# A change to a kernel

A Trainium2 kernel in raw Bass. Each change is traced through the code before it is run; then its result is given, and at the end why.

## The inputs

From the reference program:

~~~python
kernel_name = 'mk_adaln_ffn_d2_seqx_r8_b57a33'
~~~

The reference program's inputs, by name, type and shape:

~~~text
x: float32 [128, 32, 512]
cond_128: float32 [128, 128]
fside_S_0: float32 [32]
L0_cond_weight: float32 [32, 8, 9]
L0_cond_c_weight: float32 [32, 128]
L0_ffn_W_gate: float32 [512, 8]
L0_ffn_b_gate: float32 [8]
L0_ffn_W_e: float32 [8, 512, 512]
L0_ffn_b_e: float32 [8, 512]
L1_cond_W0: float32 [128, 128]
L1_cond_b0: float32 [128]
L1_cond_W1: float32 [128, 128]
L1_cond_b1: float32 [128]
L1_cond_W2: float32 [128, 8]
L1_cond_b2: float32 [8]
L1_cond_weight: float32 [8, 32, 32, 1]
L1_cond_bias_k: float32 [8, 32]
L1_ffn_qweight: int32 [64, 512]
L1_ffn_scales: float32 [512, 1]
L1_ffn_zeros: float32 [512, 1]
L1_ffn_bias: float32 [512]
~~~

## The kernel

This version passes the check below. Parts that the changes do not touch are left out, as marked.

~~~python
from contextlib import ExitStack
import numpy as np
import concourse.bass as bass
from concourse import mybir
F32 = mybir.dt.float32
BF16 = mybir.dt.bfloat16
F32R = mybir.dt.float32r
I32 = mybir.dt.int32
U32 = mybir.dt.uint32
ALU = mybir.AluOpType
ACT = mybir.ActivationFunctionType
AX = mybir.AxisListType
P = 128
N, C, L = 128, 32, 512
SUB = P // C
NG = N // SUB
TAPS, PAD, CG = 9, 4, 8
PH = L // P
B = 32
MH = P // B
SHIFTS = 3
KW = TAPS + 2 * (PH - 1)
E = 8
REGION = P + N * C
NT = (2 * N * C - E) // P + E
SURE = 2 * N * C // P
U = 4
XR = 4
FR = 8
DEPTH = 3
DR = 8
LK = L + 2
NO_PAIR = 1 << 20
EARLY = 8
AHEAD = 4
PRIMED = 4
BLOCKS = N * C // P
RS = B + 2
RK = 2 * B + 6
def live(i, n):
    return not isinstance(i, int) or 0 <= i < n
def wait(eng, sem, value):
    if not isinstance(value, int) or value > 0:
        eng.wait_ge(sem, value)
def stepped(eng, step, first, lo, hi, last):
    assert (hi - lo) % U == 0 and lo % U == 0
    for i in range(first, lo):
        step(i, i % U)
    with eng.Fori(0, (hi - lo) // U) as k:
        base = k * U + lo
        for j in range(U):
            step(base + j, j)
    for i in range(hi, last):
        step(i, i % U)
def unrolled(step, first, last):
    for i in range(first, last):
        step(i, i % U)
def ring_count(i, j, ring):
    return (i - j % ring) * (16 // ring) + 16
def build_program(nc, x, cond, fside, conv_w, ctx_w, w_gate, b_gate, w_e, b_e,
                  w0, b0, w1, b1, w2, b2, mix_w, mix_b, qweight, scales, zeros, bias, out):
    ctx = ExitStack()
    with ctx:
        def sb(name, shape, dt=F32):
            return ctx.enter_context(nc.sbuf_tensor(name, shape, dt))
        def sem(name):
            return ctx.enter_context(nc.semaphore(name))
        def dram(name, shape):
            return nc.dram_tensor(name, shape, F32, kind="Internal").ap()
        lists_d = dram("lists_d", (E * REGION, LK))
        pairs_d = dram("pairs_d", (2 * N * C, L))
        ctx_d = dram("ctx_d", (N, C))
        mixb_d = dram("mixb_d", (2, N, C))
        mix_d = dram("mix_d", (N, C, C))
        x_g = x.rearrange("(g s) c l -> g (s c) l", s=SUB)
        x_sub = x.rearrange("(g s) c l -> g c s l", s=SUB)
        out_g = out.rearrange("(g s) c l -> g (s c) l", s=SUB)
        pairs_g = pairs_d.rearrange("(g p k) n -> g p k n", p=P, k=2)
        we = sb("we", [P, E, PH, L])
        be_bc = sb("be_bc", [P, E, L])
        rows_r = sb("rows_r", [P, N * C], F32R)
        ctx_bc = rows_r[:, :].bitcast(F32)
        token_rows = rows_r[0:RK, :]
        mix_bd = sb("mix_bd", [P, NG, P])
        wq = sb("wq", [P, 4, L], F32R)
# ... lines 86 to 89 left out
        x_quad = [xt[i * C:(i + 1) * C, :, :] for i in range(XR)]
# ... lines 91 to 93 left out
        hT = lT[:, 2:4, :]
# ... lines 95 to 100 left out
        before = sb("before", [P, P], BF16)
        ones = sb("ones", [P, P], BF16)
        wconv = sb("wconv", [P, SHIFTS, PH, C])
        wg = sb("wg", [P, PH, E + P])
        bg_bc = sb("bg_bc", [P, E])
# ... lines 106 to 109 left out
        logit = sb("logit", [P, E])
        partial = sb("partial", [P, E])
# ... lines 112 to 127 left out
        one_row = sb("one_row", [P, BLOCKS])
# ... lines 129 to 151 left out
        cond_sb = sb("cond_sb", [N, P])
        condT = sb("condT", [P, N])
        cw_sb = sb("cw_sb", [C, P])
        cwT = sb("cwT", [P, C])
        fs_bc = sb("fs_bc", [P, C])
        ctx_sb = sb("ctx_sb", [N, C])
        w0_sb = sb("w0_sb", [P, P])
        w1_sb = sb("w1_sb", [P, P])
        w2_sb = sb("w2_sb", [P, E])
# ... lines 161 to 178 left out
        words = sb("words", [P, PH, L], I32)
        wsel = words[0:C, 1:4, :].bitcast(F32).rearrange("o a (b q i) -> o (a b) q i", q=PH, i=C)
        wfull = words[0:C, 0, 0:C * KW].bitcast(F32).rearrange("o (i k) -> o i k", k=KW)
        nib_shift = sb("nib_shift", [P, 1], I32)
        block_i = orow_list[:, 1, 0:BLOCKS * E].rearrange("p (j e) -> p j e", e=E)
        least_n = phases[:, 0, :, :].rearrange("p s l -> p (s l)")[:, 0:BLOCKS * E].rearrange("p (j e) -> p j e", e=E)
        pairs_first = words[:, :, :].bitcast(F32).rearrange("p (a k) n -> p a k n", k=2)
# ... lines 186 to 200 left out
        bank = [ctx.enter_context(nc.psum_tensor(f"bank{i}", [P, 512], F32)) for i in range(4)]
        ps_both = ctx.enter_context(nc.psum_tensor("bank45", [P, 2, 512], F32))
        bank += [ps_both[:, 0, :], ps_both[:, 1, :]]
        bank += [ctx.enter_context(nc.psum_tensor(f"bank{i}", [P, 512], F32)) for i in (6, 7)]
        ps_conv, ps_rank, ps_misc = bank[2:4], bank[6], bank[7]
# ... lines 206 to 211 left out
        consts = sem("consts")
# ... lines 213 to 215 left out
        wfull_zero = sem("wfull_zero")
        convw_in = sem("convw_in")
        cond_in = sem("cond_in")
        fs_in = sem("fs_in")
        gate_in = sem("gate_in")
        gate_ident = sem("gate_ident")
        partial_ready = sem("partial_ready")
        bg_in = sem("bg_in")
# ... lines 224 to 227 left out
        x_in = [sem(f"x_in{i}") for i in range(XR)]
# ... lines 229 to 232 left out
        condT_done = sem("condT_done")
        condT_ready = sem("condT_ready")
        ctx_mm = sem("ctx_mm")
        ctx_ready = sem("ctx_ready")
        ctx_out = sem("ctx_out")
        ctx_in = [sem(f"ctx_in{i}") for i in range(3)]
        deq = sem("deq")
        act_split = sem("act_split")
        dve_split = sem("dve_split")
        conv_done = sem("conv_done")
        hT_ready = sem("hT_ready")
        tok_done = sem("tok_done")
        tok_ready = sem("tok_ready")
        logit_ready = sem("logit_ready")
# ... lines 247 to 293 left out
        N_CONSTS = 16
        WARM_START = 8
        N_RANK = 10
        N_NIBBLES = N_RANK + 3 + 2 + 4 * 2
        N_DEQ = N_NIBBLES + 3 + 3 + 3
        CTX_FIRST = 2 * P
        CTX_PIECE = U * P
        zeros_t = orow_list[:, 0, :]
        lo1, hi1 = U, NG // 2
        mlp_first = NG - 2 * U
        snap = hi1
        counted = snap - 1
        N_EARLY = 19
        lo2, hi2 = 2 * U, NT // U * U - 2 * U
        block = ctx.enter_context(nc.Block())
        def filled_by(g):
            return EARLY + E * (g + 2)
        def y_of(g):
            return htok[:, g, :] if g < PRIMED else y_t[:, g % U, :]
        def pick_taps(copy, phases_of, taps_ready):
            for t in range(SHIFTS):
                for p in phases_of:
                    k0 = PH * t - p + PH - 1
                    ins = copy(wsel[:, t * PH + p, :, :], wfull[:, :, k0:k0 + PH].rearrange("o i q -> o q i"))
                ins.then_inc(taps_ready, 1)
        def split_phase(copy, q, jq, jb):
            return copy(phases[q * C:(q + 1) * C, jb, :, 1:P + 1],
                        x_quad[jq].rearrange("c s (l q) -> c q s l", q=PH)[:, q, :, :])
        @block.sync
        def _(sp):
            sp.dma_start(cond_sb[:, :], cond).then_inc(cond_in, 16)
            sp.dma_start(cw_sb[:, :], ctx_w).then_inc(cond_in, 16)
            sp.wait_ge(wfull_zero, 1)
            for s in range(C // CG):
                rows = slice(s * CG, (s + 1) * CG)
                sp.dma_start(wfull[rows, rows, PH - 1:PH - 1 + TAPS], conv_w[rows]).then_inc(convw_in, 16)
            for g in range(XR):
                sp.dma_start(x_quad[g], x_sub[g]).then_inc(x_in[g], 16)
            sp.wait_ge(ctx_ready, 1)
            sp.dma_start(ctx_d, ctx_sb[:, :]).then_inc(ctx_out, 16)
            sp.wait_ge(ctx_out, 16)
            ctx_row = ctx_d.rearrange("(a n) c -> a (n c)", a=1)
            for i, cols in enumerate((slice(0, CTX_FIRST), slice(CTX_FIRST, CTX_PIECE))):
                sp.dma_start(ctx_bc[:, cols], ctx_row[:, cols].to_broadcast((P, cols.stop - cols.start))).then_inc(ctx_in[i], 16)
            def load_we(e):
                return sp.dma_start(we[:, bass.ds(e, 1), :, :].rearrange("m a p n -> m (a p n)"),
                                    w_e[bass.ds(e, 1)].rearrange("a (m p) n -> m (a p n)", p=PH)).then_inc(we_in, 16)
            def zero_head(e):
                return sp.dma_start(lists_d[bass.ds(e * REGION, P), :], zeros_t).then_inc(head_out, 16)
            sp.wait_ge(consts, N_CONSTS)
            load_we(0)
            zero_head(0)
            with sp.Fori(0, NG // XR - 1) as k:
                cols = bass.ds(k * CTX_PIECE + CTX_PIECE, CTX_PIECE)
                for j in range(XR):
                    if j == 2:
                        sp.wait_ge(act_split, k * XR + 3)
                        sp.dma_start(ctx_bc[:, cols], ctx_row[:, cols].to_broadcast((P, CTX_PIECE))).then_inc(ctx_in[2], 16)
                    sp.wait_ge(act_split, k * XR + j + 1)
                    sp.wait_ge(dve_split, k * XR + j + 1)
                    sp.dma_start(x_quad[j], x_sub[bass.ds(k * XR + XR + j, 1)].rearrange("a c s l -> c (a s) l")).then_inc(x_in[j], 16)
                load_we(k + 1)
                zero_head(k + 1)
# ... lines 357 to 360 left out
            def list_step(s, j):
                a = s + U
                if live(a, NT):
# ... lines 364 to 374 left out
                    if isinstance(a, int) and a < XR:
                        sp.wait_ge(act_split, NG)
                        sp.wait_ge(dve_split, NG)
                    else:
# ... lines 379 to 391 left out
            def load_x(a):
                sp.dma_start(xt[:, a % XR, :], x_g[a]).then_inc(x3_in[a % XR], 16)
            def load_pairs(a):
                sp.dma_start(found[:, a % FR, :, :], pairs_g[a]).then_inc(pairs_in[a % FR], 16)
# ... lines 396 to 404 left out
            def row_step(g, j):
                sp.wait_ge(out_ready, g + 1)
                sp.dma_start(out_g[g], orow[:, j % 2, :]).then_inc(out_out[j % 2], 16)
                a = g + PRIMED + DEPTH
                if a < NG:
                    wait(sp, ya_ready, a - XR + 1)
                    load_x(a)
                    wait(sp, y_ready, a - FR + 1)
                    load_pairs(a)
# ... lines 414 to 455 left out
            def scatter_step(g, j):
                wait(pool, tok_ready, g + 1)
                wait(pool, key_ready, g + 1)
                wait(pool, rowi_ready, g + 1)
                pool.sem_inc(scatter_go, 1)
                for k in range(2):
                    pool.indirect_dma_start(lists_d, bass.IndirectOffsetOnAxis(ap=row_i[:, j, k:k + 1], axis=0),
                                            token_list[:, j, :], None, bounds_check=E * REGION - 1,
                                            oob_is_err=False).then_inc(scattered[j], 16)
# ... lines 465 to 482 left out
                        pool.dma_start(pairs_first[:, g % 2, :, :], pairs_g[g]).then_inc(first_in[g], 16)
        @block.scalar
        def _(act):
            act.dma_start(fs_bc[:, :], fside.rearrange("(a c) -> a c", a=1).to_broadcast((P, C))).then_inc(fs_in, 16)
            act.wait_ge(ident_ready, 2)
            act.copy(g0[:, 0:1], ident[:, 0:1])
            act.wait_ge(convw_in, 16 * (C // CG))
            pick_taps(act.copy, range(PH // 2, PH), act_taps)
            def step1(g, j):
                a = g + 2
                if live(a, NG):
                    ja = (j + 2) % U
                    wait(act, x_in[ja], ring_count(a, ja, XR))
                    wait(act, conv_done, a - 1)
                    for q in range(1, PH):
                        ins = split_phase(act.copy, q, ja, j % 2)
                    ins.then_inc(act_split, 1)
                b = g - 2
                if live(b, NG):
                    jb = (j - 2) % U
                    wait(act, expert_ready, b + 1)
                    act.copy(token_list[:, jb, L:LK],
                             expert_of[:, bass.ds(b, 1), 0:2].rearrange("p a k -> p (a k)")).then_inc(key_ready, 1)
                a = g - 1
                if live(a, NG):
                    ja = (j - 1) % U
                    wait(act, partial_ready, a + 1)
                    wait(act, scattered[ja], (a - ja) * (32 // U))
                    rows = htok[:, ja, :].rearrange("t (h b q l) -> t b q h l", h=MH, b=2, q=2)
                    for b in range(2):
                        ins = act.copy(rows[:, b, :, :, :],
                                       ps_both[:, b, 0:2 * (E + P)].rearrange("t (q n) -> t q n", q=2)[:, :, E:].rearrange("t q (h l) -> t q h l", h=MH))
                    ins.then_inc(tok_ready, 1)
                if isinstance(g, int) and g == -1:
                    act.dma_start(bg_bc[:, :], b_gate.rearrange("(a e) -> a e", a=1).to_broadcast((P, E))).then_inc(bg_in, 16)
                if isinstance(g, int) and hi1 + 2 <= g < hi1 + 6:
                    e = slice((g - hi1 - 2) * 2, (g - hi1 - 2) * 2 + 2)
                    act.dma_start(be_bc[:, e, :].rearrange("p e n -> p (e n)"),
                                  b_e[e].rearrange("(a e) n -> a (e n)", a=1).to_broadcast((P, 2 * L))).then_inc(be_in, 16)
                if isinstance(g, int) and g >= mlp_first:
                    if g == mlp_first:
                        act.wait_ge(mlp_in, 16 * 8)
                        act.wait_ge(mlp_mm, 1)
                        act.activation(g0[:, :], ps_misc[:, 0:N], ACT.Gelu, bias=b0_sb[:, 0:1]).then_inc(mlp_ev, 1)
                    if g == mlp_first + 1:
                        act.wait_ge(mlp_mm, 2)
                        act.activation(g1[:, :], ps_misc[:, 0:N], ACT.Gelu, bias=b1_sb[:, 0:1]).then_inc(mlp_ev, 1)
                    if g == mlp_first + 3:
                        act.wait_ge(mlp_ev, 5)
                        act.activation(att_x[:, :], att[:, :], ACT.Exp, accum_out=att_s[:, 0:1]).then_inc(mlp_ev, 1)
# ... lines 533 to 535 left out
            def step2(s, j):
                a = s
                if live(a, NT):
                    wait(act, sum_ready, a + 1)
                    wait(act, result_out[j], (a - j) * (16 // U))
                    act.activation(ring_b[:, j, :], ring_a[:, j % 2, :], ACT.Relu, scale=0.5).then_inc(result_ready, 1)
            def store_mix():
                act.wait_ge(mlp_ev, 11)
                act.wait_ge(mixb_split, 3)
                act.dma_start(mixb_d[0], mixb_hi[:, :].bitcast(F32)).then_inc(mix_out, 16)
                act.dma_start(mixb_d[1], mixb_lo[:, :].bitcast(F32)).then_inc(mix_out, 16)
                act.dma_start(mix_d, mix_sb[:, :, :]).then_inc(mix_out, 16)
            def load_mix_bias():
                act.wait_ge(mix_out, 48)
                act.wait_ge(mixb_one, 1)
                for half in range(2):
                    pair = 2 * B + 2 * half
                    act.dma_start(token_rows[pair:pair + 2, :].bitcast(F32),
                                  mixb_d[half:half + 1].rearrange("a n c -> a (n c)").to_broadcast((2, N * C))).then_inc(mix_in, 16)
            def load_mix(s):
                act.wait_ge(mixbd_zero, 1)
                rows = slice(s * C, (s + 1) * C)
                act.dma_start(mix_bd[rows, :, rows],
                              mix_d.rearrange("(g s) i o -> s i g o", s=SUB)[s]).then_inc(mix_in, 16)
# ... lines 560 to 576 left out
            def step3(g, j):
                if live(g, NG):
                    wait(act, terms_done, g + 1)
                    act.copy(token_rows[0:RS, g * P:(g + 1) * P], ps_terms[j % 2][0:RS, 0:P]).then_inc(thigh_ready, 1)
                a = g + 1
                if live(a, NG):
                    ja = (j + 1) % 2
                    wait(act, mixed_done, a + 1)
                    wait(act, lin_done, a - 1)
                    act.copy(high[:, ja, :], ps_mix[ja][:, :]).then_inc(high_ready, 1)
            stepped(act, step2, 28, 28, hi2, hi2)
            for s in range(hi2, NT):
# ... lines 589 to 595 left out
        def _(dve):
            def split_x(a, ja):
                wait(dve, x_in[ja], ring_count(a, ja, XR))
                wait(dve, conv_done, a - 1)
                split_phase(dve.tensor_copy, 0, ja, ja % 2).then_inc(dve_split, 1)
            dve.memset(wfull[:, :, :], 0.0).then_inc(wfull_zero, 1)
            dve.wait_ge(condT_done, 2)
            dve.tensor_copy(condT[:, :], ps_misc[:, 0:N]).then_inc(condT_ready, 1)
            dve.tensor_copy(cwT[:, :], ps_misc[:, N:N + C]).then_inc(condT_ready, 1)
            dve.wait_ge(ctx_mm, 1)
            dve.wait_ge(fs_in, 16)
            dve.tensor_tensor(ctx_sb[:, :], ps_misc[:, 0:C], fs_bc[:, :], ALU.add).then_inc(ctx_ready, 1)
            dve.wait_ge(convw_in, 16 * (C // CG))
            pick_taps(dve.tensor_copy, range(PH // 2), dve_taps)
            split_x(0, 0)
            for t in range(SHIFTS):
                dve.wait_ge(wT_done, t + 1)
                dve.tensor_copy(wconv[:, t, :, :].rearrange("k p o -> k (p o)"), ps_w[t][:, 0:P]).then_inc(wconv_ready, 1)
            deqs = [0]
            def deq_step(ins):
                deqs[0] += 1
                ins.then_inc(deq, 1)
                dve.wait_ge(deq, deqs[0])
            def odd_even():
                deq_step(dve.tensor_scalar(odd_i[:, :], lane_i[:, :], 1, None, ALU.bitwise_and))
                deq_step(dve.tensor_copy(odd[:, :], odd_i[:, :]))
                deq_step(dve.tensor_scalar(even[:, :], odd[:, :], -1.0, 1.0, ALU.mult, ALU.add))
            def nibble_shifts():
                dve.wait_ge(q_in, 16 * (8 + 3))
                deq_step(dve.tensor_scalar(nib_shift[:, :], lane_i[:, :], 7, None, ALU.bitwise_and))
                deq_step(dve.tensor_scalar(nib_shift[:, :], nib_shift[:, :], 2, None, ALU.logical_shift_left))
            def nibbles(first):
                nibble = orow[:, 1, :].bitcast(I32)
                for q in (first, first + 1):
                    deq_step(dve.tensor_scalar(nibble, words[:, q, :], nib_shift[:, 0:1], 15, ALU.logical_shift_right, ALU.bitwise_and))
                    deq_step(dve.tensor_copy(wq[:, q, :], nibble))
            def rank_masks():
                deq_step(dve.tensor_scalar(ones_r[:, :], zero_row[:, :], 1.0, None, ALU.add))
                deq_step(dve.tensor_scalar(cls_i[:, :], lane_i[:, :], 1, None, ALU.logical_shift_right))
                deq_step(dve.tensor_copy(cls_p[:, :], cls_i[:, :]))
                deq_step(dve.tensor_scalar(term[:, 3:4], cls_p[:, :], 0.0, -1.0, ALU.is_equal, ALU.mult))
                deq_step(dve.tensor_scalar(term[:, 0:1], cls_p[:, :], float(B // 2), -1.0, ALU.is_equal, ALU.mult))
                deq_step(dve.tensor_tensor(term[:, 0:1], term[:, 0:1], term[:, 3:4], ALU.add))
                deq_step(dve.tensor_scalar(term[:, 1:2], cls_p[:, :], float(B), None, ALU.is_equal))
                deq_step(dve.tensor_scalar(term[:, 3:4], cls_p[:, :], float(B + 1), None, ALU.is_equal))
                deq_step(dve.tensor_tensor(term[:, 1:2], term[:, 1:2], term[:, 3:4], ALU.add))
                deq_step(dve.tensor_scalar(term[:, 2:3], cls_p[:, :], float(B + 2), None, ALU.is_equal))
# ... lines 643 to 645 left out
            def rank_sums():
                dve.wait_ge(colsum_done, 1)
                deq_step(dve.tensor_tensor(full, ps_low[0][0:RK, :], scale_bc[0:RK, :], ALU.mult))
                deq_step(dve.scalar_tensor_tensor(full, zero_bc[0:RK, :], float(-L), full, ALU.mult, ALU.add))
                deq_step(dve.tensor_scalar(full, full, term[0:RK, 1:2], None, ALU.mult))
            def rank_rows():
                deq_step(dve.scalar_tensor_tensor(full, zero_bc[0:RK, :], term[0:RK, 0:1], full, ALU.mult, ALU.add))
                deq_step(dve.scalar_tensor_tensor(full, bias_bc[0:RK, :], term[0:RK, 2:3], full, ALU.mult, ALU.add))
                deq_step(dve.tensor_copy(full_high.bitcast(F32R), full))
            def rank_split():
                deq_step(dve.tensor_tensor(full_low, full, full_high, ALU.subtract))
                deq_step(dve.tensor_scalar(full, full_high, even[0:RK, 0:1], None, ALU.mult))
                deq_step(dve.scalar_tensor_tensor(terms_w[:, :], full_low, odd[0:RK, 0:1], full, ALU.mult, ALU.add))
            split_x(1, 1)
            dve.wait_ge(consts, N_CONSTS)
            dve.wait_ge(bg_in, 16)
            def mix_softmax(step):
                if step == 3:
                    dve.wait_ge(mlp_mm, 3)
                    dve.tensor_tensor(att_n[:, :], ps_misc[:, 0:E], b2_bc[:, :], ALU.add).then_inc(mlp_ev, 1)
                    dve.wait_ge(mlp_ev, 3)
                    dve.tensor_reduce(att_m[:, :], att_n[:, :], AX.X, ALU.max).then_inc(mlp_ev, 1)
                    dve.wait_ge(mlp_ev, 4)
                    dve.tensor_scalar(att[:, :], att_n[:, :], att_m[:, 0:1], None, ALU.subtract).then_inc(mlp_ev, 1)
                if step == 4:
                    dve.wait_ge(mlp_ev, 6)
                    dve.reciprocal(att_r[:, :], att_s[:, :]).then_inc(mlp_ev, 1)
                    dve.wait_ge(mlp_ev, 7)
                    dve.tensor_scalar(att_n[:, :], att_x[:, :], att_r[:, 0:1], None, ALU.mult).then_inc(mlp_ev, 1)
                if step == 5:
                    dve.wait_ge(mlp_mm, 4)
                    dve.tensor_copy(attT[:, :], ps_misc[0:E, 0:N]).then_inc(mlp_ev, 1)
            def step1(g, j):
                a, b = g - 1, g - 2
                ja, jb = (j - 1) % U, (j - 2) % U
                if isinstance(g, int) and g in (0, 2):
                    dve.wait_ge(ctx_in[g // 2], 16)
                elif j == 0 and live(g, NG):
                    wait(dve, ctx_in[2], g * (16 // U))
                if isinstance(g, int) and g >= mlp_first:
                    mix_softmax(g - mlp_first)
                if live(g, NG):
                    wait(dve, conv_done, g + 1)
                    wait(dve, tok_done, g - 1)
                    dve.tensor_tensor(hT[:, j % 2, :].rearrange("m (p s o) -> m s p o", p=PH, s=SUB),
                                      ps_conv[j % 2][:, :].rearrange("m (s p o) -> m s p o", s=SUB, p=PH),
                                      ctx_bc[:, bass.ds(g * P, P)].rearrange("m (s a o) -> m s a o", s=SUB, a=1).to_broadcast((P, SUB, PH, C)),
                                      ALU.add).then_inc(hT_ready, 1)
                if live(g + 2, NG):
                    split_x(g + 2, (j + 2) % U)
                if live(a, NG):
                    wait(dve, tok_done, a + 1)
                    dve.tensor_reduce(partial[:, :], ps_both[:, :, 0:2 * (E + P)].rearrange("t b (q n) -> t b q n", q=2)[:, :, :, 0:E].rearrange("t b q e -> t e b q"),
                                      AX.XY, ALU.add).then_inc(partial_ready, 1)
                if live(b, NG):
                    wait(dve, rank_done, b + 1)
                    wait(dve, base_ready, b)
                    dve.tensor_tensor(rank[:, :], ps_rank[:, 0:E], base[:, :], ALU.add).then_inc(rank_ready, 1)
                if live(a, NG):
                    wait(dve, partial_ready, a + 1)
                    dve.tensor_tensor(logit[:, :], partial[:, :], bg_bc[:, :], ALU.add).then_inc(logit_ready, 1)
                if live(a, NG):
                    wait(dve, logit_ready, a + 1)
                if live(b, NG):
                    wait(dve, rank_ready, b + 1)
                    dve.tensor_tensor(base[:, :], base[:, :], ps_rank[:, E:2 * E], ALU.add).then_inc(base_ready, 1)
                if live(a, NG):
                    dve.max(top[:, :], logit[:, :]).then_inc(top_ready, 1)
                    wait(dve, top_ready, a + 1)
                if live(b, NG):
                    for k in range(2):
                        dve.scalar_tensor_tensor(picked[:, k, :], iota_e[:, :], expert_of[:, bass.ds(b, 1), 1 + k:2 + k].rearrange("p a k -> p (a k)"),
                                                 rank[:, :], ALU.is_equal, ALU.mult,
                                                 accum_out=row_of[:, bass.ds(b, 1), k:k + 1].rearrange("p a k -> p (a k)")).then_inc(row_ready, 1)
                if live(a, NG):
                    dve.max_index(topi[:, :], top[:, :], logit[:, :]).then_inc(topi_ready, 1)
                if live(b, NG):
                    wait(dve, row_ready, 2 * b + 2)
                    wait(dve, scattered[jb], (b - jb) * (32 // U))
                    dve.tensor_scalar(row_i[:, jb, :], row_of[:, bass.ds(b, 1), :].rearrange("p a k -> p (a k)"), 0.0, None, ALU.add).then_inc(rowi_ready, 1)
                if live(a, NG):
                    wait(dve, topi_ready, a + 1)
                    dve.tensor_scalar(expert_of[:, bass.ds(a, 1), 1:3].rearrange("p a k -> p (a k)"), topi[:, 0:2], 0.0, None, ALU.add).then_inc(expert_ready, 1)
                    wait(dve, expert_ready, a + 1)
                    e1, e2 = (expert_of[:, bass.ds(a, 1), 1 + k:2 + k].rearrange("p a k -> p (a k)") for k in range(2))
                    dve.tensor_scalar(chosen1[:, :], iota_e[:, :], e1, None, ALU.is_equal).then_inc(chosen1_ready, 1)
                    wait(dve, chosen1_ready, a + 1)
                    wait(dve, rank_done, a - 3)
                    dve.scalar_tensor_tensor(chosen[:, ja, :], iota_e[:, :], e2, chosen1[:, :], ALU.is_equal, ALU.add).then_inc(chosen_ready, 1)
            n_early = [0]
            def early_op(*stage):
                for ins in stage:
                    ins.then_inc(early, 1)
                n_early[0] += len(stage)
            def early_wait():
                dve.wait_ge(early, n_early[0])
# ... lines 742 to 783 left out
            def step1_late(g, j):
                step1(g, j)
                if snap <= g <= snap + 10:
                    early_table(g - snap)
            def transpose_list(a, ja):
                wait(dve, list_in[ja], (a - ja) * (80 // XR) + 80)
                wait(dve, exp_done, a - AHEAD + 1)
                dve.transpose(lT[:, ja, :].rearrange("m (p h r) -> m h p r", p=PH, h=MH),
                              xt[:, ja, :].rearrange("r (h p l) -> r h p l", h=MH, p=PH)).then_inc(lT_ready, 1)
                wait(dve, result_out[ja], 16 * ((a - DR - ja) // U + 1))
                dve.scalar_tensor_tensor(pair_i[:, a % DR:a % DR + 1], keys[:, ja, 1:2], slot_expert[:, a:a + 1],
                                         keys[:, ja, 0:1], ALU.not_equal, ALU.add).then_inc(pair_ready, 1)
            def add_bias(s, j):
                if isinstance(s, int) and s < EARLY:
                    expert = dve.value_load(tab_early[0:1, 1, s:s + 1], min_val=0, max_val=E - 1)
                else:
                    expert = dve.value_load(tab[1:2, bass.ds(s - EARLY, 1)], min_val=0, max_val=E - 1)
                wait(dve, exp_done, s + 1)
                wait(dve, result_ready, s - 1)
                dve.tensor_tensor(ring_a[:, j % 2, :], ps_exp[j % 2][:, :],
                                  be_bc[:, bass.ds(expert, 1), :].rearrange("p a n -> p (a n)"), ALU.add).then_inc(sum_ready, 1)
# ... lines 805 to 823 left out
            def then(*stage):
                for ins in stage:
                    ins.then_inc(table, 1)
                n[0] += len(stage)
                dve.wait_ge(table, n[0])
# ... lines 829 to 857 left out
            def copy_mix(k):
                dve.wait_ge(mlp_mm, 5 + k)
                src = ps_kernels[k][:, :].rearrange("n (o i) -> n i o", i=C)
                dve.tensor_copy(mix_sb[:, :, k * 16:k * 16 + 16], src).then_inc(mlp_ev, 1)
            def split_mix_bias():
                dve.wait_ge(mlp_mm, 7)
                dve.tensor_copy(mixb_sb[:, :], ps_misc[:, 0:C]).then_inc(mixb_split, 1)
                dve.tensor_copy(mixb_hi[:, :], ps_misc[:, 0:C]).then_inc(mixb_split, 1)
                dve.wait_ge(mixb_split, 2)
                dve.tensor_tensor(mixb_lo[:, :], mixb_sb[:, :], mixb_hi[:, :].bitcast(F32), ALU.subtract).then_inc(mixb_split, 1)
# ... lines 868 to 875 left out
            def step2(s, j):
                if live(s + AHEAD - 2, NT):
                    transpose_list(s + AHEAD - 2, (j + AHEAD - 2) % U)
                if isinstance(s, int) and s in side_work:
                    side_work[s]()
                if live(s, NT):
                    add_bias(s, j)
# ... lines 883 to 911 left out
            def first_y(g):
                def add_pairs():
                    dve.wait_ge(x3_in[g % XR], 16)
                    dve.wait_ge(first_in[g], 16)
                    dve.tensor_tensor(htok[:, g, :], htok[:, g, :], pairs_first[:, g % 2, 0, :], ALU.add).then_inc(ya_ready, 1)
                    dve.wait_ge(ya_ready, g + 1)
                    dve.scalar_tensor_tensor(htok[:, g, :], htok[:, g, :], 1.0, pairs_first[:, g % 2, 1, :], ALU.mult, ALU.add,
                                             accum_out=ysum[:, g:g + 1]).then_inc(y_ready, 1)
                return add_pairs
            def first_low():
                dve.wait_ge(mix_in, 16 * (2 + SUB))
                step3(-1, U - 1)
            side_work = {6: split_mix_bias, 9: rank_masks, 10: odd_even, 11: nibble_shifts, 12: lambda: nibbles(0), 13: lambda: nibbles(2),
# ... lines 925 to 931 left out
        def _(pe):
            def warm_up(times):
                for _ in range(times):
                    pe.transpose(bank[0][:, 0:P], ident[:, :], ident[:, :])
            pe.wait_ge(ident_ready, 2)
            pe.wait_ge(cond_in, 32)
            pe.transpose(ps_misc[:, 0:N], cond_sb[:, :], ident[:, :]).then_inc(condT_done, 1)
            pe.transpose(ps_misc[:, N:N + C], cw_sb[:, :], ident[0:C, 0:C]).then_inc(condT_done, 1)
            pe.wait_ge(condT_ready, 2)
            pe.matmul(ps_misc[:, 0:C], condT[:, :], cwT[:, :], start=True, stop=True).then_inc(ctx_mm, 1)
            warm_up(WARM_START)
            for t in range(SHIFTS):
                pe.wait_ge(dve_taps, t + 1)
                pe.wait_ge(act_taps, t + 1)
                for p in range(PH):
                    mm = pe.transpose(ps_w[t][:, p * C:(p + 1) * C],
                                      wsel[:, t * PH + p, :, :].rearrange("o q i -> o (q i)"), ident[0:C, 0:C])
                mm.then_inc(wT_done, 1)
            warm_up(WARM_START)
            def mix_layers(step):
                if step == 0:
                    pe.wait_ge(mlp_in, 16 * 8)
                    pe.matmul(ps_misc[:, 0:N], w0_sb[:, :], condT[:, :], start=True, stop=True).then_inc(mlp_mm, 1)
                if step == 1:
                    pe.wait_ge(mlp_ev, 1)
                    pe.matmul(ps_misc[:, 0:N], w1_sb[:, :], g0[:, :], start=True, stop=True).then_inc(mlp_mm, 1)
                if step == 2:
                    pe.wait_ge(mlp_ev, 2)
                    pe.matmul(ps_misc[:, 0:E], g1[:, :], w2_sb[:, :], start=True, stop=True).then_inc(mlp_mm, 1)
                if step == 4:
                    pe.wait_ge(mlp_ev, 8)
                    pe.transpose(ps_misc[0:E, 0:N], att_n[:, :], ident[:, :]).then_inc(mlp_mm, 1)
                if step == NG + 1 - mlp_first:
                    pe.wait_ge(mlp_ev, 9)
                    for k in range(2):
                        pe.matmul(ps_kernels[k][:, :], attT[:, :], mixw_sb[:, k * 512:(k + 1) * 512], start=True, stop=True).then_inc(mlp_mm, 1)
                    pe.matmul(ps_misc[:, 0:C], attT[:, :], mixb_w[:, :], start=True, stop=True).then_inc(mlp_mm, 1)
            def count_ranks(a, ja):
                wait(pe, chosen_ready, a + 1)
                wait(pe, base_ready, a)
                pe.matmul(ps_rank[:, 0:E], before[:, :], chosen[:, ja, :], start=True, stop=True)
                pe.matmul(ps_rank[:, E:2 * E], ones[:, :], chosen[:, ja, :], start=True, stop=True).then_inc(rank_done, 1)
            def gate_and_rows(a, ja):
                wait(pe, hT_ready, a + 1)
                wait(pe, partial_ready, a)
                wait(pe, tok_ready, a)
                if isinstance(a, int) and a == 0:
                    pe.wait_ge(gate_in, 16)
                    pe.wait_ge(gate_ident, PH)
                    pe.wait_ge(consts, N_CONSTS)
                for p in range(PH):
                    cols = slice(p % 2 * (E + P), (p % 2 + 1) * (E + P))
                    mm = pe.matmul(ps_both[:, p // 2, cols], hT[:, ja % 2, p * P:(p + 1) * P], wg[:, p, :], start=True, stop=True)
                mm.then_inc(tok_done, 1)
            def step1(g, j):
                if live(g, NG):
                    wait(pe, act_split, g + 1)
                    wait(pe, dve_split, g + 1)
                    wait(pe, hT_ready, g - 1)
                    if isinstance(g, int) and g == 0:
                        pe.wait_ge(wconv_ready, SHIFTS)
                    for s in range(SUB):
                        for t in range(SHIFTS):
                            mm = pe.matmul(ps_conv[j % 2][:, s * P:(s + 1) * P], phases[:, j % 2, s, t:t + P],
                                           wconv[:, t, :, :].rearrange("k p o -> k (p o)"),
                                           start=(t == 0), stop=(t == SHIFTS - 1))
                    mm.then_inc(conv_done, 1)
                for_rank = (count_ranks, g - 2, (j - 2) % U)
                for_gate = (gate_and_rows, g - 1, (j - 1) % U)
                last = isinstance(g, int) and g == NG
                for part, a, ja in (for_gate, for_rank) if last else (for_rank, for_gate):
                    if live(a, NG):
                        part(a, ja)
                if isinstance(g, int) and g >= mlp_first:
                    mix_layers(g - mlp_first)
            stepped(pe, step1, 0, lo1, hi1, NG)
            def product(s, j):
                if isinstance(s, int) and s < EARLY:
                    expert = pe.value_load(tab_early[0:1, 1, s:s + 1], min_val=0, max_val=E - 1)
                else:
                    expert = pe.value_load(tab[1:2, bass.ds(s - EARLY, 1)], min_val=0, max_val=E - 1)
                wait(pe, lT_ready, s + 1)
                wait(pe, sum_ready, s - 1)
                for p in range(PH):
                    mm = pe.matmul(ps_exp[j % 2][:, :], lT[:, j, p * P:(p + 1) * P],
                                   we[:, bass.ds(expert, 1), p, :].rearrange("m a n -> m (a n)"),
                                   start=(p == 0), stop=(p == PH - 1))
                mm.then_inc(exp_done, 1)
            def step2(s, j):
                if isinstance(s, int) and s >= SURE:
# ... lines 1022 to 1051 left out
            def mix_group(a):
                wait(pe, y_ready, a + 1)
                wait(pe, low_ready, a - 1)
                for q in range(4):
                    mm = pe.matmul(ps_mix[a % 2][:, q * P:(q + 1) * P], y_of(a)[:, q * P:(q + 1) * P],
                                   mix_bd[:, a, :], start=True, stop=True)
                mm.then_inc(mixed_done, 1)
            def sum_terms(a):
                wait(pe, tlow_ready, a - 1)
                pe.matmul(ps_terms[a % 2][0:RS, 0:P], ysum[:, a % FR:a % FR + 1].to_broadcast((P, RS)),
                          mix_bd[:, a, :], start=True, stop=True).then_inc(terms_done, 1)
# ... lines 1063 to 1099 left out
_INS = ['x', 'cond_128', 'fside_S_0', 'L0_cond_weight', 'L0_cond_c_weight', 'L0_ffn_W_gate', 'L0_ffn_b_gate',
# ... lines 1101 to 1103 left out
def kernel(**inputs):
# ... lines 1105 to 1108 left out
    for name in _INS:
        a = np.ascontiguousarray(inputs[name])
        arrays[f"in_{name}"] = a
        args.append(nc.dram_tensor(f"in_{name}", a.shape, mybir.dt.from_np(a.dtype), kind="ExternalInput").ap())
    result = nc.dram_tensor("out", (N, C, L), F32, kind="ExternalOutput").ap()
# ... lines 1114 to 1117 left out
~~~

## The check

Each version is built for the chip and then run in the instruction-level simulator with its race detector on. The run must end, and the outputs must be finite and agree with the reference within bounds. A version can fail by a data race, a semaphore race, a deadlock, NaN or inf, wrong values, a read of memory that it has not written, or a refusal by the build. The simulator fills memory that was never written with NaN and refuses most reads of bytes that still belong to an earlier tile.

## Change 1, to the kernel above

~~~diff
--- before.py
+++ after.py
@@ -69,7 +69,6 @@
             return nc.dram_tensor(name, shape, F32, kind="Internal").ap()
         lists_d = dram("lists_d", (E * REGION, LK))
         pairs_d = dram("pairs_d", (2 * N * C, L))
-        ctx_d = dram("ctx_d", (N, C))
         mixb_d = dram("mixb_d", (2, N, C))
         mix_d = dram("mix_d", (N, C, C))
         x_g = x.rearrange("(g s) c l -> g (s c) l", s=SUB)
@@ -79,7 +78,6 @@
         we = sb("we", [P, E, PH, L])
         be_bc = sb("be_bc", [P, E, L])
         rows_r = sb("rows_r", [P, N * C], F32R)
-        ctx_bc = rows_r[:, :].bitcast(F32)
         token_rows = rows_r[0:RK, :]
         mix_bd = sb("mix_bd", [P, NG, P])
         wq = sb("wq", [P, 4, L], F32R)
@@ -152,9 +150,9 @@
         cond_sb = sb("cond_sb", [N, P])
         condT = sb("condT", [P, N])
         cw_sb = sb("cw_sb", [C, P])
-        cwT = sb("cwT", [P, C])
-        fs_bc = sb("fs_bc", [P, C])
-        ctx_sb = sb("ctx_sb", [N, C])
+        cwT = sb("cwT", [P, SUB, C])
+        fs_col = sb("fs_col", [P, 1])
+        ctx_col = sb("ctx_col", [P, NG])
         w0_sb = sb("w0_sb", [P, P])
         w1_sb = sb("w1_sb", [P, P])
         w2_sb = sb("w2_sb", [P, E])
@@ -179,6 +177,7 @@
         words = sb("words", [P, PH, L], I32)
         wsel = words[0:C, 1:4, :].bitcast(F32).rearrange("o a (b q i) -> o (a b) q i", q=PH, i=C)
         wfull = words[0:C, 0, 0:C * KW].bitcast(F32).rearrange("o (i k) -> o i k", k=KW)
+        gate_bias = words[:, 3, 0:NG * E].bitcast(F32).rearrange("p (g e) -> p g e", e=E)
         nib_shift = sb("nib_shift", [P, 1], I32)
         block_i = orow_list[:, 1, 0:BLOCKS * E].rearrange("p (j e) -> p j e", e=E)
         least_n = phases[:, 0, :, :].rearrange("p s l -> p (s l)")[:, 0:BLOCKS * E].rearrange("p (j e) -> p j e", e=E)
@@ -233,9 +232,9 @@
         condT_done = sem("condT_done")
         condT_ready = sem("condT_ready")
         ctx_mm = sem("ctx_mm")
+        gate_sum = sem("gate_sum")
         ctx_ready = sem("ctx_ready")
-        ctx_out = sem("ctx_out")
-        ctx_in = [sem(f"ctx_in{i}") for i in range(3)]
+        gbias_ready = sem("gbias_ready")
         deq = sem("deq")
         act_split = sem("act_split")
         dve_split = sem("dve_split")
@@ -296,8 +295,6 @@
         N_RANK = 10
         N_NIBBLES = N_RANK + 3 + 2 + 4 * 2
         N_DEQ = N_NIBBLES + 3 + 3 + 3
-        CTX_FIRST = 2 * P
-        CTX_PIECE = U * P
         zeros_t = orow_list[:, 0, :]
         lo1, hi1 = U, NG // 2
         mlp_first = NG - 2 * U
@@ -321,20 +318,17 @@
                         x_quad[jq].rearrange("c s (l q) -> c q s l", q=PH)[:, q, :, :])
         @block.sync
         def _(sp):
+            sp.dma_start(x_quad[0], x_sub[0]).then_inc(x_in[0], 16)
+            sp.wait_ge(wfull_zero, 1)
+            for s in range(2):
+                rows = slice(s * CG, (s + 1) * CG)
+                sp.dma_start(wfull[rows, rows, PH - 1:PH - 1 + TAPS], conv_w[rows]).then_inc(convw_in, 16)
             sp.dma_start(cond_sb[:, :], cond).then_inc(cond_in, 16)
             sp.dma_start(cw_sb[:, :], ctx_w).then_inc(cond_in, 16)
-            sp.wait_ge(wfull_zero, 1)
-            for s in range(C // CG):
-                rows = slice(s * CG, (s + 1) * CG)
-                sp.dma_start(wfull[rows, rows, PH - 1:PH - 1 + TAPS], conv_w[rows]).then_inc(convw_in, 16)
-            for g in range(XR):
+            for g in range(1, XR):
                 sp.dma_start(x_quad[g], x_sub[g]).then_inc(x_in[g], 16)
-            sp.wait_ge(ctx_ready, 1)
-            sp.dma_start(ctx_d, ctx_sb[:, :]).then_inc(ctx_out, 16)
-            sp.wait_ge(ctx_out, 16)
-            ctx_row = ctx_d.rearrange("(a n) c -> a (n c)", a=1)
-            for i, cols in enumerate((slice(0, CTX_FIRST), slice(CTX_FIRST, CTX_PIECE))):
-                sp.dma_start(ctx_bc[:, cols], ctx_row[:, cols].to_broadcast((P, cols.stop - cols.start))).then_inc(ctx_in[i], 16)
+            for s in range(SUB):
+                sp.dma_start(fs_col[s * C:(s + 1) * C, :], fside.rearrange("(c a) -> c a", a=1)).then_inc(fs_in, 16)
             def load_we(e):
                 return sp.dma_start(we[:, bass.ds(e, 1), :, :].rearrange("m a p n -> m (a p n)"),
                                     w_e[bass.ds(e, 1)].rearrange("a (m p) n -> m (a p n)", p=PH)).then_inc(we_in, 16)
@@ -344,11 +338,7 @@
             load_we(0)
             zero_head(0)
             with sp.Fori(0, NG // XR - 1) as k:
-                cols = bass.ds(k * CTX_PIECE + CTX_PIECE, CTX_PIECE)
                 for j in range(XR):
-                    if j == 2:
-                        sp.wait_ge(act_split, k * XR + 3)
-                        sp.dma_start(ctx_bc[:, cols], ctx_row[:, cols].to_broadcast((P, CTX_PIECE))).then_inc(ctx_in[2], 16)
                     sp.wait_ge(act_split, k * XR + j + 1)
                     sp.wait_ge(dve_split, k * XR + j + 1)
                     sp.dma_start(x_quad[j], x_sub[bass.ds(k * XR + XR + j, 1)].rearrange("a c s l -> c (a s) l")).then_inc(x_in[j], 16)
@@ -483,7 +473,11 @@
                         pool.dma_start(pairs_first[:, g % 2, :, :], pairs_g[g]).then_inc(first_in[g], 16)
         @block.scalar
         def _(act):
-            act.dma_start(fs_bc[:, :], fside.rearrange("(a c) -> a c", a=1).to_broadcast((P, C))).then_inc(fs_in, 16)
+            act.wait_ge(wfull_zero, 1)
+            for s in range(2, C // CG):
+                rows = slice(s * CG, (s + 1) * CG)
+                act.dma_start(wfull[rows, rows, PH - 1:PH - 1 + TAPS], conv_w[rows]).then_inc(convw_in, 16)
+            act.dma_start(bg_bc[:, :], b_gate.rearrange("(a e) -> a e", a=1).to_broadcast((P, E))).then_inc(bg_in, 16)
             act.wait_ge(ident_ready, 2)
             act.copy(g0[:, 0:1], ident[:, 0:1])
             act.wait_ge(convw_in, 16 * (C // CG))
@@ -508,13 +502,14 @@
                     ja = (j - 1) % U
                     wait(act, partial_ready, a + 1)
                     wait(act, scattered[ja], (a - ja) * (32 // U))
+                    if isinstance(g, int) and a == 0:
+                        act.wait_ge(ctx_ready, SUB)
                     rows = htok[:, ja, :].rearrange("t (h b q l) -> t b q h l", h=MH, b=2, q=2)
                     for b in range(2):
-                        ins = act.copy(rows[:, b, :, :, :],
-                                       ps_both[:, b, 0:2 * (E + P)].rearrange("t (q n) -> t q n", q=2)[:, :, E:].rearrange("t q (h l) -> t q h l", h=MH))
+                        ins = act.activation(rows[:, b, :, :, :],
+                                             ps_both[:, b, 0:2 * (E + P)].rearrange("t (q n) -> t q n", q=2)[:, :, E:].rearrange("t q (h l) -> t q h l", h=MH),
+                                             ACT.Identity, bias=ctx_col[:, bass.ds(a, 1)])
                     ins.then_inc(tok_ready, 1)
-                if isinstance(g, int) and g == -1:
-                    act.dma_start(bg_bc[:, :], b_gate.rearrange("(a e) -> a e", a=1).to_broadcast((P, E))).then_inc(bg_in, 16)
                 if isinstance(g, int) and hi1 + 2 <= g < hi1 + 6:
                     e = slice((g - hi1 - 2) * 2, (g - hi1 - 2) * 2 + 2)
                     act.dma_start(be_bc[:, e, :].rearrange("p e n -> p (e n)"),
@@ -599,18 +594,15 @@
                 wait(dve, conv_done, a - 1)
                 split_phase(dve.tensor_copy, 0, ja, ja % 2).then_inc(dve_split, 1)
             dve.memset(wfull[:, :, :], 0.0).then_inc(wfull_zero, 1)
-            dve.wait_ge(condT_done, 2)
-            dve.tensor_copy(condT[:, :], ps_misc[:, 0:N]).then_inc(condT_ready, 1)
-            dve.tensor_copy(cwT[:, :], ps_misc[:, N:N + C]).then_inc(condT_ready, 1)
-            dve.wait_ge(ctx_mm, 1)
-            dve.wait_ge(fs_in, 16)
-            dve.tensor_tensor(ctx_sb[:, :], ps_misc[:, 0:C], fs_bc[:, :], ALU.add).then_inc(ctx_ready, 1)
             dve.wait_ge(convw_in, 16 * (C // CG))
             pick_taps(dve.tensor_copy, range(PH // 2), dve_taps)
             split_x(0, 0)
             for t in range(SHIFTS):
                 dve.wait_ge(wT_done, t + 1)
                 dve.tensor_copy(wconv[:, t, :, :].rearrange("k p o -> k (p o)"), ps_w[t][:, 0:P]).then_inc(wconv_ready, 1)
+            dve.wait_ge(condT_done, 2)
+            dve.tensor_copy(condT[:, :], ps_misc[:, 0:N]).then_inc(condT_ready, 1)
+            dve.tensor_copy(cwT[:, :, :], ps_misc[:, N:N + C].rearrange("k (a c) -> k a c", a=1).to_broadcast((P, SUB, C))).then_inc(condT_ready, 1)
             deqs = [0]
             def deq_step(ins):
                 deqs[0] += 1
@@ -658,7 +650,21 @@
                 deq_step(dve.scalar_tensor_tensor(terms_w[:, :], full_low, odd[0:RK, 0:1], full, ALU.mult, ALU.add))
             split_x(1, 1)
             dve.wait_ge(consts, N_CONSTS)
-            dve.wait_ge(bg_in, 16)
+            def context_columns():
+                dve.wait_ge(ctx_mm, 1)
+                dve.wait_ge(fs_in, 16 * SUB)
+                for s in range(SUB):
+                    rows = slice(s * C, (s + 1) * C)
+                    dve.tensor_scalar(ctx_col[rows, :], ps_misc[rows, 0:N].rearrange("p (g s) -> p s g", s=SUB)[:, s, :],
+                                      fs_col[rows, 0:1], None, ALU.add).then_inc(ctx_ready, 1)
+                dve.wait_ge(gate_sum, 1)
+                dve.wait_ge(ctx_ready, SUB)
+                dve.tensor_tensor(gate_bias[:, :, :], ctx_col[:, :].rearrange("p (g a) -> p g a", a=1).to_broadcast((P, NG, E)),
+                                  ps_misc[:, 2 * N:2 * N + E].rearrange("p (a e) -> p a e", a=1).to_broadcast((P, NG, E)), ALU.mult).then_inc(gbias_ready, 1)
+                dve.wait_ge(gbias_ready, 1)
+                dve.wait_ge(bg_in, 16)
+                dve.tensor_tensor(gate_bias[:, :, :], gate_bias[:, :, :],
+                                  bg_bc[:, :].rearrange("p (a e) -> p a e", a=1).to_broadcast((P, NG, E)), ALU.add).then_inc(gbias_ready, 1)
             def mix_softmax(step):
                 if step == 3:
                     dve.wait_ge(mlp_mm, 3)
@@ -678,19 +684,15 @@
             def step1(g, j):
                 a, b = g - 1, g - 2
                 ja, jb = (j - 1) % U, (j - 2) % U
-                if isinstance(g, int) and g in (0, 2):
-                    dve.wait_ge(ctx_in[g // 2], 16)
-                elif j == 0 and live(g, NG):
-                    wait(dve, ctx_in[2], g * (16 // U))
                 if isinstance(g, int) and g >= mlp_first:
                     mix_softmax(g - mlp_first)
                 if live(g, NG):
                     wait(dve, conv_done, g + 1)
                     wait(dve, tok_done, g - 1)
-                    dve.tensor_tensor(hT[:, j % 2, :].rearrange("m (p s o) -> m s p o", p=PH, s=SUB),
-                                      ps_conv[j % 2][:, :].rearrange("m (s p o) -> m s p o", s=SUB, p=PH),
-                                      ctx_bc[:, bass.ds(g * P, P)].rearrange("m (s a o) -> m s a o", s=SUB, a=1).to_broadcast((P, SUB, PH, C)),
-                                      ALU.add).then_inc(hT_ready, 1)
+                    dve.tensor_copy(hT[:, j % 2, :].rearrange("m (p s o) -> m s p o", p=PH, s=SUB),
+                                    ps_conv[j % 2][:, :].rearrange("m (s p o) -> m s p o", s=SUB, p=PH)).then_inc(hT_ready, 1)
+                if isinstance(g, int) and g == 0:
+                    context_columns()
                 if live(g + 2, NG):
                     split_x(g + 2, (j + 2) % U)
                 if live(a, NG):
@@ -703,7 +705,9 @@
                     dve.tensor_tensor(rank[:, :], ps_rank[:, 0:E], base[:, :], ALU.add).then_inc(rank_ready, 1)
                 if live(a, NG):
                     wait(dve, partial_ready, a + 1)
-                    dve.tensor_tensor(logit[:, :], partial[:, :], bg_bc[:, :], ALU.add).then_inc(logit_ready, 1)
+                    if isinstance(g, int) and a == 0:
+                        dve.wait_ge(gbias_ready, 2)
+                    dve.tensor_tensor(logit[:, :], partial[:, :], gate_bias[:, bass.ds(a, 1), :].rearrange("p a e -> p (a e)"), ALU.add).then_inc(logit_ready, 1)
                 if live(a, NG):
                     wait(dve, logit_ready, a + 1)
                 if live(b, NG):
@@ -934,12 +938,10 @@
                 for _ in range(times):
                     pe.transpose(bank[0][:, 0:P], ident[:, :], ident[:, :])
             pe.wait_ge(ident_ready, 2)
+            warm_up(WARM_START)
             pe.wait_ge(cond_in, 32)
             pe.transpose(ps_misc[:, 0:N], cond_sb[:, :], ident[:, :]).then_inc(condT_done, 1)
             pe.transpose(ps_misc[:, N:N + C], cw_sb[:, :], ident[0:C, 0:C]).then_inc(condT_done, 1)
-            pe.wait_ge(condT_ready, 2)
-            pe.matmul(ps_misc[:, 0:C], condT[:, :], cwT[:, :], start=True, stop=True).then_inc(ctx_mm, 1)
-            warm_up(WARM_START)
             for t in range(SHIFTS):
                 pe.wait_ge(dve_taps, t + 1)
                 pe.wait_ge(act_taps, t + 1)
@@ -947,7 +949,15 @@
                     mm = pe.transpose(ps_w[t][:, p * C:(p + 1) * C],
                                       wsel[:, t * PH + p, :, :].rearrange("o q i -> o (q i)"), ident[0:C, 0:C])
                 mm.then_inc(wT_done, 1)
-            warm_up(WARM_START)
+            def context_products():
+                pe.wait_ge(condT_ready, 2)
+                pe.matmul(ps_misc[:, 0:N], cwT[:, :, :].rearrange("k s c -> k (s c)"), condT[:, :], start=True, stop=True).then_inc(ctx_mm, 1)
+                pe.wait_ge(gate_in, 16)
+                pe.wait_ge(consts, N_CONSTS)
+                for p in range(PH):
+                    mm = pe.matmul(ps_misc[:, 2 * N:2 * N + E], one_row[:, 0:1].to_broadcast((P, P)), wg[:, p, 0:E],
+                                   start=(p == 0), stop=(p == PH - 1))
+                mm.then_inc(gate_sum, 1)
             def mix_layers(step):
                 if step == 0:
                     pe.wait_ge(mlp_in, 16 * 8)
@@ -996,6 +1006,8 @@
                                            wconv[:, t, :, :].rearrange("k p o -> k (p o)"),
                                            start=(t == 0), stop=(t == SHIFTS - 1))
                     mm.then_inc(conv_done, 1)
+                if isinstance(g, int) and g == 0:
+                    context_products()
                 for_rank = (count_ranks, g - 2, (j - 2) % U)
                 for_gate = (gate_and_rows, g - 1, (j - 1) % U)
                 last = isinstance(g, int) and g == NG
~~~

### Trace

1. The hunks in order.
 - The DRAM tensor `ctx_d` and the view `ctx_bc` of `rows_r` go.
 - `cwT` becomes [128,4,32]; `fs_col` [128,1] and `ctx_col` [128,32] replace `fs_bc` and `ctx_sb`.
 - `gate_bias` is a new view of `words[:, 3, 0:256]`.
 - `gate_sum` and `gbias_ready` replace `ctx_out` and `ctx_in`; two constants go.
 - The sync queue reorders its loads, issues two of four conv pieces and four `fs_col` loads, and loses the context stores and broadcasts.
 - The scalar queue takes the other two conv pieces and issues `bg_bc` earlier. Its `tok_ready` copy becomes an Identity activation with a bias.
 - The vector prologue is reordered. `context_columns` is added at g=0, `hT` becomes a plain copy, and `logit` adds `gate_bias`.
 - The tensor queue reorders warm-ups and adds `context_products` at g=0, in `ps_misc` columns 0:128 and 256:264 (bank 7).

2. Is the algebra kept? The old add put `ctx[4g+s,o]` on token (s,o) for every m and phase.
 - Row: the `wg` columns from `E` on reproduce the token row, so a bias per token partition is equivalent.
 - Logit: the addition is ctx times the sum over m and p of `wg[m,p,e]`. The four `one_row` products with `start=(p == 0)` accumulate that sum, provided `one_row` is all ones (its fill is left out).
 - `cwT[k,s,c]` against `condT` gives ctx[n,c] in row 32s+c. The slice `"p (g s) -> p s g"[:, s, :]` selects n=4g+s. For s=3, g=31, n=127.
 - `fs_col` rows 32s+c hold fside[c].
 The indices agree.

3. Conv weights and loads. `wfull_zero` is waited by sync and scalar before their pieces. The four pieces add 64 to `convw_in`, and both tap users wait 16*4=64, the full total, so the mixture of queues is harmless. `cond_in` is 32 for two loads. `fs_in` is 64 for four, waited as `16 * SUB`. `bg_in` is waited at 16 before its only read. The x ring still receives one load per slot in the prologue.

4. Does `gate_bias` overwrite live conv taps? `wsel` is rows 1:4 of `words` on partitions 0:32. Row 3 holds t=2, indices 8..11. The tensor engine's t=2 transposes increment `wT_done` to 3, and vector executes `dve.wait_ge(wT_done, t + 1)` up to 3 before `context_columns`. The scalar-written taps precede those transposes through `act_taps`. This closes.

5. Do later loads into `words` overtake the `gate_bias` reads, which last until a=31? The integer weights land there under `q_in`, and `pairs_first` is another view. The lines that issue the `q_in` loads are left out, so this remains open and carries no verdict.

6. Removed waits. With `ctx_bc` gone, the `ctx_in` waits protect nothing else that is printed. Were rows of `rows_r` relying on it for finite content? `token_rows` uses 70 rows: 0:34 are copied by scalar, 64:68 come from `mixb_d`, and the others are written in omitted lines of step3 or around `mixb_one`. No printed line shows a dependence.

7. Progress at the start.
 - Tensor: warm-up, `cond_in`, two transposes into bank 7, taps, then conv at g=0, then `condT_ready` 2.
 - Vector: taps, `split_x(0, 0)`, three `wconv` copies, then `condT_done` 2, giving `condT_ready` 2, before `split_x(1, 1)`.
 - Conv g=0 needs `act_split` 1, `dve_split` 1 and `wconv_ready` 3, none of which needs context.
 - At g=0 vector waits `conv_done` 1, copies `hT`, then waits `ctx_mm` 1 and `gate_sum` 1. Tensor reaches both without needing later vector work, given `gate_in` and `consts`.
 - Scalar at g=1 waits `ctx_ready` 4.
 No cycle appears in the printed lines.

8. Operands. `ps_misc[rows, ...]` starts at partitions 0, 32, 64, 96, matching its output and scalar. Each vector instruction has only one PSUM tensor input. Identity takes a [128,1] bias and appears in every table set, as the Trainium skill's ScalarE page states for the cheap filler functions. `one_row[:, 0:1].to_broadcast((P, P))` has the form of the `ysum` operand in `sum_terms`. Nothing here suggests a refusal.

9. Bank 7, access by access.
 - Tensor writes `ps_misc[:, 0:N]` and increments `ctx_mm`.
 - Tensor then waits only `gate_in` 16 and `consts` 16, and writes `ps_misc[:, 2 * N:2 * N + E]` four times, incrementing `gate_sum` on the last.
 - Vector waits `ctx_mm` 1 and `fs_in` 64, and reads `ps_misc[rows, 0:N]` four times, incrementing `ctx_ready` to 4. Only then comes `dve.wait_ge(gate_sum, 1)`.
 Does any line order the four gate products against the four reads? Tensor has no wait on `ctx_ready`, and vector has not yet waited on `gate_sum`. Neither direction is ordered.

10. Are different columns enough? A bank is 2 KiB, 512 fp32 columns, so 0:128 and 256:264 share one. The products write all 128 partitions, so every quadrant is common to both sides. The Trainium skill's PSUM page says a TensorE write together with a VectorE read on one bank and quadrant raises a collision even at disjoint columns, and that guards must go by bank and quadrant. The code elsewhere follows this: scalar waits `partial_ready` before reading other columns of `ps_both` than vector's reduce.

11. Can they meet in time? Both start from the end of conv g=0. Vector first copies 512 PSUM columns into `hT`, while tensor runs the 128-column context product and then four weight loads with 8-column products. These are comparable durations, and a late `gate_in` moves the products further into the reads. Separation by luck is possible, but no semaphore imposes it.

12. Remaining users of bank 7. The condT transposes are read after `condT_done` 2, and the context product waits `condT_ready` 2. The `gate_bias` multiply waits `gate_sum` 1. The later `mix_layers` products follow many `hT_ready` waits, and vector increments `hT_ready` for g=1 only after `context_columns`. These close.

13. The later ranges hold: `gate_bias` and `ctx_col` are read at a=0, 15 and 31 within 32 groups. The `gbias_ready` 2 and `ctx_ready` 4 waits at a=0 cover all groups.

14. Weighing: the algebra, counts and progress hold. The fault on printed lines is the unordered pair in bank 7 at g=0, met before any output. It depends on the detector treating a bank as one resource, as the check's mention of data races and the skill page suggest. The omitted `words` loads are a lesser doubt. The forecast is a data race, as a PSUM bank conflict between the gate-sum products and the context-column reads.

Verdict before the run: it fails with a data race (chance of passing: 42 in 100).

### Result

The version failed with a data race.

~~~text
PsumBankConflict: PSUM bank conflict (core 0): DVE READ(bank7) and the earlier PE WRITE(bank7) both use PSUM bank 7, partitions 0-31, and nothing orders them: the earlier instruction is PE instruction #39 and engine DVE is only synchronized with PE instructions through #35.
Prior Instruction I-6325 :  PE Matmult out=[dt.float32@bank7_set+256:[[512, 128], [1, 8]]] in=[dt.float32@wg_set+408:[[544, 128], [1, 8]], dt.float32@one_row_set:[[32, 128], [0, 128]]] start_tensor_calc=False stop_tensor_calc=True tile_size=(128, 128) tile_position=(0, 0)  update:S[gate_sum]++1
Current Instruction I-3026 : DVE TensorScalarPtr wait:S[fs_in]>=64 out=[dt.float32@ctx_col_set:[[32, 32], [1, 32]]] in=[dt.float32@bank7_set:[[512, 32], [4, 32]], dt.float32@fs_col_set:[[1, 32], [1, 1]]] op0=AluOpType.add reverse0=False op1=AluOpType.bypass reverse1=False apply_transpose=False is_tensor_scalar_addr=False is_scalar_tensor_tensor=False is_tensor_tensor_scan=False negate_second_output=False  update:S[ctx_ready]++1
Prior Instruction Traceback:
  File
~~~

## Trying a fix

Step 9 found this pair and step 10 the shared bank: PE #39 is the last gate product, columns 256:264; #35 is the product behind `ctx_mm`; the DVE read is `s = 0`, partitions 0-31. The `gate_sum` wait must precede all four reads.

~~~diff
--- before.py
+++ after.py
@@ -653,4 +653,5 @@
             def context_columns():
                 dve.wait_ge(ctx_mm, 1)
+                dve.wait_ge(gate_sum, 1)
                 dve.wait_ge(fs_in, 16 * SUB)
                 for s in range(SUB):
@@ -658,5 +659,4 @@
                     dve.tensor_scalar(ctx_col[rows, :], ps_misc[rows, 0:N].rearrange("p (g s) -> p s g", s=SUB)[:, s, :],
                                       fs_col[rows, 0:1], None, ALU.add).then_inc(ctx_ready, 1)
-                dve.wait_ge(gate_sum, 1)
                 dve.wait_ge(ctx_ready, SUB)
                 dve.tensor_tensor(gate_bias[:, :, :], ctx_col[:, :].rearrange("p (g a) -> p g a", a=1).to_broadcast((P, NG, E)),
~~~

The last product increments `gate_sum`, so every read follows all five products. Their columns are disjoint, so the context data survives. Tensor reaches `gate_sum` without `ctx_ready`, so no printed cycle arises, and no count changes. The next printed writes to bank 7 come at `mlp_first`, behind later `hT_ready` counts. The left-out loads into `words`, which could overtake `gate_bias`, are the main remaining doubt, since the run stopped before them. Chance of passing: 80 in 100.

The patched version passed the check.

The pass confirms that moving `dve.wait_ge(gate_sum, 1)` ahead of the four reads orders the pair; the patched version was not run on a chip. It cures the fault without adding a wait. It gives up the overlap of those reads with the gate products. A tensor wait on `ctx_ready` at `SUB` before the gate products would also order them. The forecast's doubt about loads into `words` rested on left-out lines.

## Why change 1 failed

The rule that decides the case, stated by the message and by the Trainium skill's PSUM page, is that accesses by two engines must be ordered per bank and quadrant, not per column. Before the change the context product was the only tensor write to bank 7 between the `condT` copies and the read, and `ctx_mm` covered it.

A chip would be harmed if the accesses overlap: the skill page reports `PSUM_COLLISION` and wrong data for a TensorE write beside a VectorE read even at disjoint columns. This kernel's overlap on a chip was not run.

The trace in hindsight. The forecast was right. Step 9 decided it by listing the waits on both sides of bank 7; step 10 closed the disjoint-column escape, and the result bears both out. The patched version keeps the `gate_bias` view of `words` and the removal of `ctx_bc`, so step 5's open doubt about omitted `q_in` loads and step 6's about `rows_r` did not fail there; both rested on left-out lines, as did `one_row` in step 2. Step 1 says that the tensor queue reorders warm-ups; the diff moves one `warm_up(WARM_START)` call and drops the other, which does not bear on the race. Step 11's comparison of durations was an estimate. Step 7's progress finding also rested on omitted producers of `gate_in` and `consts`.

To carry over. When a change places a second TensorE result in a PSUM bank and quadrant whose first result another engine reads, check for a wait that orders the later write and that read, in either direction, even if the columns are disjoint.
